# A change to a kernel

A Trainium2 kernel in raw Bass. Each change is traced through the code before it is run; then its result is given, and at the end why.

## The inputs

From the reference program:

~~~python
kernel_name = 'mk_early_fusion_d1_tok_img1024_r4_4797b3'
~~~

The reference program's inputs, by name, type and shape:

~~~text
x: float32 [16, 3, 96, 96]
txt: float32 [16, 128, 256]
L0_tok_W_lin: float32 [256, 768]
L0_tok_b_lin: float32 [256]
L0_tok_class_token: float32 [1, 1, 256]
L0_tok_position_embeddings: float32 [1, 37, 256]
L0_attn_Wq: float32 [256, 256]
L0_attn_Wk: float32 [256, 64]
L0_attn_Wv: float32 [256, 64]
L0_attn_Wo: float32 [256, 256]
L0_ffn_w1: float32 [1024, 256]
L0_ffn_conv_w: float32 [1024, 1, 3]
L0_ffn_conv_b: float32 [1024]
L0_ffn_w2: float32 [256, 1024]
~~~

## The kernel

This version passes the check below. Parts that the changes do not touch are left out, as marked.

~~~python
import numpy as np
from contextlib import ExitStack
import concourse.bass as bass
from concourse import mybir
F32 = mybir.dt.float32
BF16 = mybir.dt.bfloat16
F32R = mybir.dt.float32r
U16 = mybir.dt.uint16
I8 = mybir.dt.int8
ALU = mybir.AluOpType
ACT = mybir.ActivationFunctionType
AX = mybir.AxisListType
B = 16
CH, IMG, PATCH = 3, 96, 16
GRID = IMG // PATCH
NPATCH = GRID * GRID
TXT = 128
SEQ = 1 + NPATCH + TXT
D = 256
HQ, HKV, HD = 16, 4, 16
REP = HQ // HKV
HALF_WINDOW = 32
HID = 1024
# ... lines 24 to 28 left out
PAIRS = B // 2
T = 2 * SEQ
NT = 3
TT = T // NT
KD = D // 128
MH = HID // 128
QB = 30
NB = T // QB
QP = REP * QB
KW = QB + 2 * HALF_WINDOW
SLOTS = 4
GROUPS = [range(g, min(g + SLOTS, NB)) for g in range(0, NB, SLOTS)]
NG = len(GROUPS)
VS = 2 * HD
# ... lines 43 to 45 left out
QK = HKV * HD
QC = REP * QK
QKC = QC + QK
ROW = 2 * QKC + QK
S1 = SEQ - 1
LOADS = 4
PER_LOAD = B // LOADS
LROWS = PER_LOAD * CH * GRID
KP = CH * PATCH * PATCH // 128
NTOK = B * NPATCH
FIRST_TOK = 2 * NPATCH
# ... lines 57 to 63 stand in the diff
SEEN = [[keys_of(t) for t in range(QB * j, QB * (j + 1))] for j in range(NB)]
KEY0 = [min(lo for lo, hi in seen) // 2 * 2 if j < NB // 2 else min(lo for lo, hi in seen) for j, seen in enumerate(SEEN)]
WIDTH = [-(-(max(hi for lo, hi in seen) - k0) // 2) * 2 for seen, k0 in zip(SEEN, KEY0)]
def edges(j):
    lo, hi = max(lo for lo, hi in SEEN[j]) - KEY0[j], min(hi for lo, hi in SEEN[j]) - KEY0[j]
    if lo >= hi:
        return 0, 1, WIDTH[j]
# ... lines 71 to 79 left out
def tok_pieces(s):
    out = []
    for b in range(B):
        lo, hi = max(NPATCH * b, TOK_AT[s]), min(NPATCH * (b + 1), TOK_AT[s + 1])
        if lo < hi:
            t, row = ((0, 1), (1, SEQ - TT + 1))[b % 2]
            out.append((lo - TOK_AT[s], hi - lo, b // 2, t, row + lo - NPATCH * b))
    return out
def tok_tiles(n):
    return [s for s in range(TOKT) if any(p[2] == n for p in tok_pieces(s))]
C_ID = 0
C_REST = 128
C_ROPE = C_REST
# ... lines 93 to 99 stand in the diff
        _a, _b, _step, _w = V_RUNS[-1]
        _gap = KEY0[_j] - KEY0[_j - 1]
        _wide = max(_w, WIDTH[_j])
        if _gap in (0, QB) and (_b - _a == 1 or _gap == _step) and KEY0[_j] + _wide <= T:
            V_RUNS[-1] = (_a, _j + 1, _gap, _wide)
            continue
# ... lines 106 to 108 left out
ORDER = {
# ... lines 110 to 669 left out
    'sp.load_v': (
# ... lines 671 to 679 left out
    'sp.place_k': (
# ... lines 681 to 689 left out
    'sp.store': (
# ... lines 691 to 700 left out
ONCE = {
# ... lines 702 to 714 left out
    'sp.move_tok': (1, 2, 3, 6),
}
def times_of(name):
    if name in ONCE:
        return [(t, k) for k, t in enumerate(ONCE[name])]
    return [(t, (n, k)) for n, row in enumerate(ORDER[name]) for k, t in enumerate(row) if t is not None]
TICKS = sorted({t for name in (*ORDER, *ONCE) for t, _ in times_of(name)})
def due(name):
    at = {}
    for t, item in times_of(name):
        at.setdefault(t, []).append(item)
    return at
def constants():
    c = np.zeros((128, C_END), np.float32)
    c[:, C_ID:C_ID + 128] = np.eye(128, dtype=np.float32)
    for kv in range(HKV):
# ... lines 731 to 739 stand in the diff
    cos, sin = np.cos(ang), np.sin(ang)
    tab = np.zeros((T, 2, HD), np.float32)
    tab[:, 0, 0::2], tab[:, 0, 1::2] = cos, cos
    tab[:, 1, 0::2], tab[:, 1, 1::2] = sin, -sin
    c[0:TT, C_ROPE:C_KVM] = tab.reshape(NT, TT, 2 * HD).transpose(1, 0, 2).reshape(TT, -1)
    q = np.arange(QB)
    masks = np.zeros((QB, MASK_AT[NB]), np.float32)
    for j in range(NB):
        tq, tk = QB * j + q[:, None], KEY0[j] + np.arange(WIDTH[j])[None, :]
        seen = (tq // SEQ == tk // SEQ) & (abs(tq - tk) <= HALF_WINDOW)
        hide = np.where(seen, 0.0, NEG)
        first, cnt, size = edges(j)
        for e in range(cnt):
            at = first if cnt == 1 else e * (WIDTH[j] - size)
            masks[:, MASK_AT[j] + e * size:MASK_AT[j] + (e + 1) * size] = hide[:, at:at + size]
    masks = np.repeat(masks, REP, axis=0)
    bits = (np.ascontiguousarray(masks).view(np.uint32) >> 16).astype(np.uint16)
    return c, bits
def build(nc, x, txt, ident_d, lin_d, pos_d, cls_d, consts, wqk_d, maskbits, wo_d, conv_d, w1, w2, out):
    with ExitStack() as ctx:
        def sb(name, shape, dt=F32):
            return ctx.enter_context(nc.sbuf_tensor(name, shape, dt))
        def sem(name):
            return ctx.enter_context(nc.semaphore(name))
        def sems(name, n):
            return [sem(f"{name}{k}") for k in range(n)]
        def carve(region, offset, rows, shape, dt=F32):
            size = int(np.prod(shape))
            cols = {F32: size, BF16: size // 2, I8: size // 4}[dt]
            view = region[0:rows, offset:offset + cols]
# ... lines 770 to 774 left out
            return view, offset + cols
        cst = sb("cst", [128, C_END])
        ident = cst[:, C_ID:C_ID + 128]
        rope_tab = cst[0:TT, C_ROPE:C_KVM].rearrange("p (t s h) -> p t s h", t=NT, s=2)
        kvmask = cst[:, C_KVM:C_KVM + HKV]
        magic = cst[:, C_MAGIC:C_MAGIC + 1]
# ... lines 781 to 787 left out
        wo_sb = sb("wo_sb", [128, 2, D])
# ... lines 789 to 791 left out
        w2T = sb("w2T", [128, MH, D], BF16)
# ... lines 793 to 797 left out
        raw, at = carve(shared, 0, LROWS, [LOADS, PATCH * IMG])
        srt, at = carve(shared, at, LROWS, [2, GRID, PATCH * PATCH])
        w1n, at = carve(shared, 0, 128, [MH, D])
        w2n, at = carve(shared, at, 128, [2, HID])
        u0, at = carve(shared, 0, 128, [MH, T])
        gm, at = carve(shared, at, 128, [3, T])
        g8, at = carve(shared, at, 128, [MH, T], I8)
        gq, at = carve(shared, at, 128, [MH, T], BF16)
        xn2, at = carve(shared, at, TT, [NT, D])
        kT, at = carve(shared, at, 128, [2, T])
        wn = sb("wn", [128, MH * D + 2 * HID])
        pixT, at = carve(wn, 0, 128, [KP, NTOK])
        at = MH * D + 2 * HID
        th, at = carve(wn, 0, 128, [MH, T])
        fold, at = carve(wn, at, 128, [2, T])
        late = sb("late", [128, MH * D + KP * D])
        w1q, at = carve(late, 0, 128, [MH, D], BF16)
        w2q, at = carve(late, at, 128, [2, HID], BF16)
        wlT, at = carve(late, at, 128, [KP, D])
        u1, at = carve(late, 0, 128, [MH, T])
        us = (u0, u1)
        posb = sb("posb", [POSR, D])
        clsb = sb("clsb", [1, 2, D])
        tokp = sb("tokp", [128, 2, D])
        h = sb("h", [TT, PAIRS, NT, D])
        st1 = sb("st1", [TT, NT, 6])
        mv1 = sb("mv1", [TT, NT, 2])
        ve1 = sb("ve1", [TT, NT])
# ... lines 826 to 831 stand in the diff
        qkr = sb("qkr", [TT, QKC])
        qsp = sb("qsp", [TT, NT, ROW])
        q_hl = [sb(f"q_hl{i}", [128, T, REP]) for i in range(2)]
        kbd = [sb(f"kbd{i}", [128, 2, HKV, T]) for i in range(2)]
        v_rows = [nc.dram_tensor(f"v_rows{i}", (T, QK), F32, kind="Internal").ap() for i in range(2)]
        vw = [sb(f"vw{i}", [KW, NB, VS, HKV]) for i in range(2)]
# ... lines 838 to 843 left out
        ctxP = sb("ctxP", [128, 2, T])
# ... lines 845 to 849 left out
        xT_hi = sb("xT_hi", [128, KD, T])
        xT_lo = sb("xT_lo", [128, KD, T])
        am2 = sb("am2", [TT, 4, NT])
        banks = [ctx.enter_context(nc.psum_tensor(f"bank{k}", [128, 512], F32)) for k in range(8)]
        S_BANKS, C_BANK, N_BANK, F_BANK, Z_BANKS = banks[0:2], *banks[3:6], (banks[6], banks[7], banks[2])
        PIX_BANKS = S_BANKS
        sums = Z_BANKS[1][:, 510:512]
        def xn_bank(n, k):
            return F_BANK if n else (F_BANK, C_BANK)[k]
        def qk_bank(n, t):
            return F_BANK if n else (N_BANK, Z_BANKS[2], F_BANK)[t]
        def q_bank(n, t):
            return F_BANK if n else (N_BANK, Z_BANKS[2], F_BANK)[t]
        def xs_bank(n, k):
            return (Z_BANKS if n < PAIRS - 1 else (F_BANK, N_BANK))[k]
        def up_bank(n, m):
            return Z_BANKS[m % 3] if n < PAIRS - 1 else (*S_BANKS, C_BANK, Z_BANKS[2])[m % 4]
        def down_bank(n, t):
            return Z_BANKS[t] if n < PAIRS - 1 else (*Z_BANKS[0:2], S_BANKS[0])[t]
        def k_bank(n, part):
            return F_BANK if n else (C_BANK, N_BANK)[part]
        ident_in, wlin_in, consts_in, pos_in, cls_in, wqk_in = (sem(s) for s in (
            "ident_in", "wlin_in", "consts_in", "pos_in", "cls_in", "wqk_in"))
        wts_in, w12_in, mask_in = sem("wts_in"), sem("w12_in"), sem("mask_in")
        img_in = sems("img_in", LOADS)
        sorted_v, sorted_a = sem("sorted_v"), sem("sorted_a")
        pix_turned, pix_kept_a, pix_kept_v = sem("pix_turned"), sem("pix_kept_a"), sem("pix_kept_v")
# ... lines 877 to 882 stand in the diff
        tok_summed, tok_kept = sem("tok_summed"), sem("tok_kept")
        w_absed, w_sumall, w_ternary, w_turned, w_kept = (sem(s) for s in (
            "w_absed", "w_sumall", "w_ternary", "w_turned", "w_kept"))
        w_clipped, w_scaled, w_rounded, w_capped = (sem(s) for s in ("w_clipped", "w_scaled", "w_rounded", "w_capped"))
        stats1, aggr1, var1, rstd1, xn_made = (sem(s) for s in ("stats1", "aggr1", "var1", "rstd1", "xn_made"))
        xn_turned, xn_kept = sem("xn_turned"), sem("xn_kept")
        qk_done, qk_kept = sem("qk_done"), sem("qk_kept")
        rope_parts, roped, q_high, q_split = sems("rope_parts", NT), sems("roped", NT), sems("q_high", NT), sems("q_split", NT)
        q_turned, q_kept, k_turned, k_kept = sem("q_turned"), sem("q_kept"), sem("k_turned"), sem("k_kept")
        v_out, v_in, k_in = sem("v_out"), sems("v_in", 2), sems("k_in", 2)
        kbd_zeroed = sem("kbd_zeroed")
        scored, maxed, shifted, exped = sem("scored"), sem("maxed"), sem("shifted"), sem("exped")
        p_turned, p_kept, ctx_done = sem("p_turned"), sem("p_kept"), sem("ctx_done")
        ctx_kept, ctx_turned, sums_inv, ctx_normed = (sem(s) for s in (
            "ctx_kept", "ctx_turned", "sums_inv", "ctx_normed"))
        ctx_picked, sel_kept, wo_done, h1_made = sem("ctx_picked"), sem("sel_kept"), sem("wo_done"), sem("h1_made")
        stats2, aggr2, var2, rstd2, xn2_made = (sem(s) for s in ("stats2", "aggr2", "var2", "rstd2", "xn2_made"))
        max1, clip1, scale1, undo1, x_rounded, xs_made = (sem(s) for s in (
            "max1", "clip1", "scale1", "undo1", "x_rounded", "xs_made"))
        xs_turned, x_high, x_low = sem("xs_turned"), sem("x_high"), sem("x_low")
        up_done, mid_tap, left_tap, conv_done, tanhed, silued = (sem(s) for s in (
            "up_done", "mid_tap", "left_tap", "conv_done", "tanhed", "silued"))
        absed, folded, part_maxed, g_maxed, max_turned, max2, clip2, scale2, undo2 = (sem(s) for s in (
            "absed", "folded", "part_maxed", "g_maxed", "max_turned", "max2", "clip2", "scale2", "undo2"))
        scale_spread, g_scaled, g_kept, down_done, ffn_added = (sem(s) for s in (
            "scale_spread", "g_scaled", "g_kept", "down_done", "ffn_added"))
        stored = sem("stored")
        out_v = out.rearrange("(n b) s d -> n (b s) d", b=2).rearrange("n (t p) d -> n p t d", t=NT)
        txt_v = txt.rearrange("(n b) s d -> b s n d", b=2)
        first2 = SEQ - TT
        txt0 = 1 + NPATCH
        n00 = TT - txt0
        n10 = TT - first2 - txt0
        TXT_PARTS = [
            (txt0, txt0 + 64, 0, 0, 0),
            (txt0 + 64, TT, 0, 0, 64),
            (0, first2, 1, 0, n00),
            (first2 + txt0, TT, 1, 1, 0),
            (0, TT, 2, 1, n10),
        ]
# ... lines 923 to 937 stand in the diff
                eng.wait_ge(tok_in[s], 16 * len(tok_pieces(s)))
        block = ctx.enter_context(nc.Block())
        @block.sync
        def _(sp):
            xv = x.rearrange("b c (hp py) w -> (b c hp) (py w)", py=PATCH)
            def load_img(i):
# ... lines 944 to 949 stand in the diff
                load_img(i)
            def move_tokens(s):
                sp.wait_ge(tok_kept, s + 1)
# ... lines 953 to 960 stand in the diff
                sp.wait_ge(v_ones, 1)
                if n >= 2:
                    sp.wait_ge(ctx_done, NB * (n - 1))
                    sp.wait_ge(v_in[n % 2], V_READ * (n // 2))
                sp.wait_ge(qk_kept, NT * (n + 1))
                rows = v_rows[n % 2]
                sp.dma_start(rows.rearrange("(t p) c -> p t c", p=TT), qk[:, :, QKC:]).then_inc(v_out, 16)
                sp.wait_ge(v_out, 16 * (n + 1))
                for a, b, step, w in V_RUNS:
                    windows = bass.AP(tensor=rows.tensor, offset=rows.offset + KEY0[a] * QK,
                                      ap=[[QK, w], [step * QK, b - a], [1, QK]])
                    sp.dma_start(vw[n % 2][0:w, a:b, 0:HD, :].rearrange("p j h v -> p j (h v)"),
                                 windows).then_inc(v_in[n % 2], 16)
            def place_k(n):
                sp.wait_ge(k_kept, 2 * (n + 1))
                if n == 1:
                    sp.wait_ge(kbd_zeroed, 1)
                else:
                    sp.wait_ge(scored, NB * (n - 1))
                for kv in range(HKV):
                    for at in (HD * kv, QK + HD * kv):
                        sp.dma_start(kbd[n % 2][at:at + HD, :, kv, :], kT[at:at + HD, :, :]).then_inc(k_in[n % 2], 16)
            def store(n):
                if n == PAIRS - 1:
                    for t in range(NT):
                        sp.wait_ge(ffn_added, NT * n + t + 1)
                        sp.dma_start(out_v[n][:, t, :], h[:, n, t, :]).then_inc(stored, 16)
                    return
                sp.wait_ge(ffn_added, NT * (n + 1))
                sp.dma_start(out_v[n], h[:, n, :, :]).then_inc(stored, 16)
            work = {name: due("sp." + name) for name in (
                "load_v", "place_k", "move_tok", "store")}
            for q in TICKS:
                for n, _ in work["load_v"].get(q, ()):
                    load_v(n)
                for n, _ in work["place_k"].get(q, ()):
                    place_k(n)
                for s in work["move_tok"].get(q, ()):
                    move_tokens(s + 1)
                for n, _ in work["store"].get(q, ()):
                    store(n)
# ... lines 1002 to 1007 stand in the diff
            pool.wait_ge(zeroed, 2)
            nc.gpsimd.memset(vw[0][:, :, HD, :], 1.0)
            nc.gpsimd.memset(vw[1][:, :, HD, :], 1.0)
# ... lines 1011 to 1018 stand in the diff
                if n:
                    pool.wait_ge(made, n)
                nc.gpsimd.tensor_tensor(rs[:, :], ve[:, :], half_neg[:, :], ALU.pow).then_inc(done, 1)
            def norm1(n):
                if n:
                    pool.wait_ge(xn_turned, KD * n)
                pool.wait_ge(rstd1, n + 1)
                for t in range(NT):
                    o = nc.gpsimd.tensor_scalar(xn[:, t, :], h[:, n, t, :], mv1[:, t, 0:1], rs1[:, t:t + 1],
                                                ALU.subtract, ALU.mult)
                o.then_inc(xn_made, 1)
            def rope(n, t):
# ... lines 1031 to 1039 left out
                nc.gpsimd.tensor_tensor(rc[:, :].rearrange("p (h d) -> p h d", h=heads), q_v,
                                        rope_tab[:, t, 0, :].unsqueeze(1).to_broadcast([TT, heads, HD]), ALU.mult)
                nc.gpsimd.tensor_tensor(rsn[:, :].rearrange("p (h d) -> p h d", h=heads), q_v,
                                        rope_tab[:, t, 1, :].unsqueeze(1).to_broadcast([TT, heads, HD]),
                                        ALU.mult).then_inc(rope_parts[t], 1)
                pool.wait_ge(rope_parts[t], n + 1)
                for e in range(2):
                    o = nc.gpsimd.tensor_tensor(qkr[:, e::2], rc[:, e::2], rsn[:, 1 - e::2], ALU.add)
# ... lines 1048 to 1054 left out
                nc.gpsimd.tensor_scalar(s_v[:, :, 0, :].bitcast(F32R), r_v, 1.0, 1.0, ALU.mult, ALU.mult)
                nc.gpsimd.tensor_scalar(qsp[:, t, 2 * QKC:].bitcast(F32R), qkr[:, QC:], 1.0, 1.0,
                                        ALU.mult, ALU.mult).then_inc(q_high[t], 1)
# ... lines 1058 to 1060 left out
            def norm2(n):
# ... lines 1062 to 1064 left out
                for t in range(NT):
                    o = nc.gpsimd.tensor_scalar(xn2[:, t, :], h[:, n, t, :], mv2[:, t, 0:1], rs2[:, t:t + 1],
                                                ALU.subtract, ALU.mult)
                o.then_inc(xn2_made, 1)
            def dequant_x(n):
                pool.wait_ge(undo1, n + 1)
                pool.wait_ge(x_rounded, n + 1)
                for t in range(NT):
                    o = nc.gpsimd.tensor_scalar(xn2[:, t, :], xn2[:, t, :], MAGIC, am1[:, 3, t:t + 1],
                                                ALU.subtract, ALU.mult)
# ... lines 1075 to 1083 left out
                    rstd(n, var2, ve2, rs2, xn2_made, rstd2)
                for n, _ in work["norm2"].get(q, ()):
                    norm2(n)
                for n, _ in work["dequant_x"].get(q, ()):
                    dequant_x(n)
                for n, t in work["rope"].get(q, ()):
                    rope(n, t)
# ... lines 1091 to 1099 stand in the diff
                if i >= 2:
                    act.wait_ge(pix_turned, 2 * (i - 1))
# ... lines 1102 to 1114 stand in the diff
            keep_pix(0)
            keep_patch(0)
            act.dma_start(mask_sb[:, :], maskbits).then_inc(mask_in, 16)
            act.dma_start(wo_sb[:, :, :], wo_d).then_inc(wts_in, 16)
            act.dma_start(conv[:, :, :], conv_d).then_inc(wts_in, 16)
            def load_w12():
                act.wait_ge(sorted_a, 3)
# ... lines 1122 to 1124 left out
            def keep_xn(n, k):
# ... lines 1126 to 1128 left out
                nc.scalar.copy(xnT[:, k, :], xn_bank(n, k)[:, 0:T]).then_inc(xn_kept, 1)
            def keep_qk(n, t):
# ... lines 1131 to 1134 left out
                nc.scalar.copy(qk[:, t, :], qk_bank(n, t)[0:TT, 0:QKC + QK]).then_inc(qk_kept, 1)
            def keep_q(n, t):
# ... lines 1137 to 1139 left out
                nc.scalar.copy(q_hl[n % 2][:, t * TT:(t + 1) * TT, :].bitcast(F32R),
                               q_bank(n, t)[:, 0:REP * TT].rearrange("p (r c) -> p c r", r=REP)).then_inc(q_kept, 1)
            def keep_k(n, part):
                act.wait_ge(k_turned, 2 * n + part + 1)
                if n:
# ... lines 1145 to 1148 left out
                    nc.scalar.copy(kT[:, part, :].bitcast(F32R), k_bank(n, part)[:, 0:T]).then_inc(k_kept, 1)
                else:
                    for kv in range(HKV):
                        o = nc.scalar.activation(kbd[0][:, part, kv, :].bitcast(F32R), k_bank(0, part)[:, 0:T], ACT.Copy,
# ... lines 1153 to 1161 left out
            def keep_p(n, j):
# ... lines 1163 to 1166 left out
                nc.scalar.copy(pT[0:WIDTH[j], g % 3, :], S_BANKS[g % 2][0:WIDTH[j], 0:HKV * QP]).then_inc(p_kept, 1)
            def keep_ctx(n, k):
# ... lines 1169 to 1172 left out
                nc.scalar.copy(ctxT[:, 0:len(js) * QP], C_BANK[:, 0:len(js) * QP]).then_inc(ctx_kept, 1)
            def keep_sel(n, k):
# ... lines 1175 to 1178 left out
                at = js[0] * QB
                turned = N_BANK[:, 0:(len(js) + 1) // 2 * QP].rearrange("p (i q c e) -> p e c i q", q=QB, c=2, e=2)
                for odd in range(2):
                    cnt = (len(js) + 1 - odd) // 2
                    for e in range(2):
                        dst = ctxP[QK * e:QK * (e + 1), :, at:at + len(js) * QB].rearrange("p c (j q) -> p c j q", q=QB)
                        o = nc.scalar.copy(dst[:, :, odd::2, :], turned[QK * odd:QK * (odd + 1), e, :, 0:cnt, :])
# ... lines 1186 to 1192 left out
            def high_x(n):
# ... lines 1194 to 1196 left out
                for k in range(KD):
                    o = nc.scalar.copy(xT_hi[:, k, :].bitcast(F32R), xs_bank(n, k)[:, 0:T])
                o.then_inc(x_high, 1)
            def mid(n, m):
# ... lines 1201 to 1203 left out
                elif n:
                    act.wait_ge(tok_summed, TOKT)
                    act.wait_ge(w_kept, 4)
                nc.scalar.activation(us[n % 2][:, m, :], up_bank(n, m)[:, 0:T], ACT.Identity, bias=cb[:, m:m + 1],
# ... lines 1208 to 1218 left out
            def conv_g(n, p):
# ... lines 1220 to 1222 left out
                if n == PAIRS - 1:
                    for k in range(FINE * p, FINE * (p + 1)):
                        act.wait_ge(g_scaled, NP * n + k + 1)
                        piece = slice(HALFC // FINE * k, HALFC // FINE * (k + 1))
                        nc.scalar.copy(gq[:, piece, :], g8[:, piece, :]).then_inc(g_kept, 1)
                else:
                    act.wait_ge(g_scaled, NP * n + p + 1)
                    nc.scalar.copy(gq[:, ms, :], g8[:, ms, :]).then_inc(g_kept, 1)
            def keep_ternary(s):
                act.wait_ge(w_turned, s + 1)
                src = Z_BANKS[s % 2][:, :].bitcast(BF16)
                if s < 2:
                    nc.scalar.copy(w1T[:, s, :].bitcast(F32R), src).then_inc(w_kept, 1)
                else:
                    nc.scalar.copy(w2T[:, :, (s - 2) * 128:(s - 1) * 128],
                                   src.rearrange("p (m d) -> p m d", m=MH)).then_inc(w_kept, 1)
# ... lines 1239 to 1280 left out
        def _(dve):
# ... lines 1282 to 1284 left out
            nc.vector.tensor_scalar(neg_id[:, :].bitcast(F32R), ident[0:QP, 0:QP], -1.0, None,
                                    ALU.mult).then_inc(neg_made, 1)
            def sort_pix_dve(i):
                dve.wait_ge(img_in[i], 16)
                if i >= 2:
                    dve.wait_ge(pix_turned, 2 * (i - 1))
# ... lines 1291 to 1301 stand in the diff
                nc.vector.tensor_reduce(wabs[:, 2 * half + n:2 * half + n + 1], w, axis=AX.XY, op=ALU.add,
                                        apply_absolute_value=True).then_inc(w_absed, 1)
            def ternary(n, part):
                w, tern = ((w1n, w1q), (w2n, w2q))[n]
                if n == 0 and part == 0:
                    dve.wait_ge(w_sumall, 1)
                    nc.vector.tensor_scalar(wstat[:, 0:2], sums, 1.0 / (HID * D), CLIP_MIN,
                                            ALU.mult, ALU.max).then_inc(w_clipped, 1)
                    dve.wait_ge(w_clipped, 1)
                    nc.vector.tensor_scalar(w1s[:, :], wstat[:, 0:1], 1.0, None, ALU.mult)
                    nc.vector.tensor_scalar(w2s[:, :], wstat[:, 1:2], 0.5, None, ALU.mult)
                    nc.vector.reciprocal(wstat[:, 2:4], wstat[:, 0:2]).then_inc(w_scaled, 1)
                if part == 0:
                    dve.wait_ge(w_scaled, 1)
                    nc.vector.tensor_scalar(w[:, :, :], w[:, :, :], wstat[:, 2 + n:3 + n], MAGIC,
                                            ALU.mult, ALU.add).then_inc(w_rounded, 1)
# ... lines 1318 to 1324 left out
            def stats1_of(n):
# ... lines 1326 to 1336 left out
                nc.vector.tensor_scalar(ve1[:, :], mv1[:, :, 1], LN_EPS, None, ALU.add).then_inc(var1, 1)
            def norm1(n):
# ... lines 1339 to 1341 left out
                for t in range(NT):
                    o = nc.vector.tensor_scalar(xn[:, t, :], h[:, n, t, :], mv1[:, t, 0:1], rs1[:, t:t + 1],
                                                ALU.subtract, ALU.mult)
                o.then_inc(xn_made, 1)
            def rope_first(t):
# ... lines 1347 to 1352 left out
                nc.vector.tensor_tensor(rot.rearrange("p (h d) -> p h d", h=heads), q_v,
                                        rope_tab[:, t, 0, :].unsqueeze(1).to_broadcast([TT, heads, HD]), ALU.mult)
                nc.vector.tensor_tensor(swap.rearrange("p (h d) -> p h d", h=heads), q_v,
                                        rope_tab[:, t, 1, :].unsqueeze(1).to_broadcast([TT, heads, HD]),
                                        ALU.mult).then_inc(rope_parts[t], 1)
                dve.wait_ge(rope_parts[t], 1)
                for e in range(2):
                    o = nc.vector.tensor_tensor(both[:, e::2], rot[:, e::2], swap[:, 1 - e::2], ALU.add)
# ... lines 1361 to 1369 left out
            def keep_k_first():
                dve.wait_ge(k_turned, 2)
                for kv in range(HKV):
                    o = nc.vector.tensor_scalar(kbd[0][:, 1, kv, :].bitcast(F32R), k_bank(0, 1)[:, 0:T],
                                                kvmask[:, kv:kv + 1], None, ALU.mult)
                o.then_inc(k_kept, 1)
            def max_s(n, j):
# ... lines 1377 to 1380 left out
                nc.vector.tensor_reduce(mx[:, g % 4, :].bitcast(F32R),
                                        S_BANKS[g % 2][0:QP, 0:HKV * WIDTH[j]].rearrange("p (k c) -> p k c", k=HKV),
                                        axis=AX.X, op=ALU.max).then_inc(maxed, 1)
            def norm(n, k):
                cnt = len(GROUPS[k])
                dve.wait_ge(ctx_turned, NG * n + k + 1)
                src = N_BANK[0:QP, 0:cnt * 128].rearrange("p (c v) -> p c v", v=VS)
                nc.vector.reciprocal(rcp[:, 0:cnt * HKV], src[:, :, HD]).then_inc(sums_inv, 1)
                dve.wait_ge(sums_inv, NG * n + k + 1)
                nc.vector.tensor_tensor(ctxn[:, 0:cnt, :].rearrange("p c (v d) -> p (c v) d", d=HD), src[:, :, 0:HD],
                                        rcp[:, 0:cnt * HKV].unsqueeze(2).to_broadcast([QP, cnt * HKV, HD]),
                                        ALU.mult).then_inc(ctx_normed, 1)
            def add_att(n, t):
                dve.wait_ge(wo_done, NT * n + t + 1)
                nc.vector.tensor_tensor(h[:, n, t, :], N_BANK[0:TT, 0:D], h[:, n, t, :], ALU.add).then_inc(h1_made, 1)
                dve.wait_ge(h1_made, NT * n + t + 1)
                nc.vector.bn_stats(st2[:, t, :], h[:, n, t, :]).then_inc(stats2, 1)
            def var_2(n):
# ... lines 1399 to 1405 left out
                nc.vector.tensor_scalar(ve2[:, :], mv2[:, :, 1], LN_EPS, None, ALU.add).then_inc(var2, 1)
            def norm2(n):
# ... lines 1408 to 1410 left out
                for t in range(NT):
                    o = nc.vector.tensor_scalar(xn2[:, t, :], h[:, n, t, :], mv2[:, t, 0:1], rs2[:, t:t + 1],
                                                ALU.subtract, ALU.mult)
                o.then_inc(xn2_made, 1)
            def quant_x(n):
                dve.wait_ge(undo1, n + 1)
                for t in range(NT):
                    o = nc.vector.tensor_scalar(xn2[:, t, :], xn2[:, t, :], am1[:, 2, t:t + 1], MAGIC, ALU.mult, ALU.add)
                o.then_inc(x_rounded, 1)
                dve.wait_ge(x_rounded, n + 1)
                for t in range(NT):
                    o = nc.vector.tensor_scalar(xn2[:, t, :], xn2[:, t, :], MAGIC, am1[:, 3, t:t + 1],
                                                ALU.subtract, ALU.mult)
                o.then_inc(xs_made, 1)
            def max_x(n):
# ... lines 1426 to 1429 left out
                nc.vector.tensor_reduce(am1[:, 0, :], xn2[:, :, :], axis=AX.X, op=ALU.max,
                                        apply_absolute_value=True).then_inc(max1, 1)
                dve.wait_ge(max1, n + 1)
                nc.vector.tensor_scalar(am1[:, 1, :], am1[:, 0, :], CLIP_MIN, 1.0 / QMAX, ALU.max, ALU.mult).then_inc(clip1, 1)
                dve.wait_ge(clip1, n + 1)
                nc.vector.reciprocal(am1[:, 2, :], am1[:, 1, :]).then_inc(scale1, 1)
                nc.vector.tensor_scalar(am1[:, 3, :], am1[:, 1, :], w1s[0:TT, 0:1], None, ALU.mult).then_inc(undo1, 1)
            def low_x(n):
# ... lines 1438 to 1440 left out
                for k in range(KD):
                    o = nc.vector.tensor_tensor(xT_lo[:, k, :].bitcast(F32R), xs_bank(n, k)[:, 0:T], xT_hi[:, k, :],
                                                ALU.subtract)
                o.then_inc(x_low, 1)
            def left(n, m):
                z_v = up_bank(n, m)[:, 0:T].rearrange("p (b s) -> p b s", b=2)
                u_v = us[n % 2][:, m, :].rearrange("p (b s) -> p b s", b=2)
                dve.wait_ge(mid_tap, MH * n + m + 1)
                nc.vector.scalar_tensor_tensor(out=u_v[:, :, 1:SEQ], in0=z_v[:, :, 0:S1], scalar=cw[:, m, 0:1],
                                               in1=u_v[:, :, 1:SEQ], op0=ALU.mult, op1=ALU.add).then_inc(left_tap, 1)
            def right(n, m):
                z_v = up_bank(n, m)[:, 0:T].rearrange("p (b s) -> p b s", b=2)
                u_v = us[n % 2][:, m, :].rearrange("p (b s) -> p b s", b=2)
                dve.wait_ge(left_tap, MH * n + m + 1)
                nc.vector.scalar_tensor_tensor(out=u_v[:, :, 0:S1], in0=z_v[:, :, 1:SEQ], scalar=cw[:, m, 2:3],
                                               in1=u_v[:, :, 0:S1], op0=ALU.mult, op1=ALU.add).then_inc(conv_done, 1)
            def silu(n, p):
                ms = slice(HALFC * p, HALFC * (p + 1))
                dve.wait_ge(tanhed, NP * n + p + 1)
                nc.vector.scalar_tensor_tensor(out=us[n % 2][:, ms, :], in0=th[:, ms, :], scalar=1.0, in1=us[n % 2][:, ms, :],
                                               op0=ALU.add, op1=ALU.mult).then_inc(silued, 1)
# ... lines 1462 to 1478 left out
            def scale_2(n):
# ... lines 1480 to 1482 left out
                nc.vector.tensor_reduce(am2[:, 0, :], xs_bank(n, 0)[0:TT, 0:NT * 128].rearrange("p (t c) -> p t c", t=NT),
                                        axis=AX.X, op=ALU.max).then_inc(max2, 1)
                dve.wait_ge(max2, n + 1)
                nc.vector.tensor_scalar(am2[:, 1, :], am2[:, 0, :], 2 * CLIP_MIN, 1.0 / QMAX, ALU.max, ALU.mult).then_inc(clip2, 1)
# ... lines 1487 to 1490 left out
                nc.vector.tensor_scalar(am2[:, 3, :], am2[:, 1, :], w2s[0:TT, 0:1], None, ALU.mult).then_inc(undo2, 1)
            def quant_g(n, p):
# ... lines 1493 to 1495 left out
                parts = FINE if n == PAIRS - 1 else 1
                for k in range(parts * p, parts * (p + 1)):
                    ms = slice(HALFC // parts * k, HALFC // parts * (k + 1))
                    nc.vector.tensor_tensor(g8[:, ms, :], us[n % 2][:, ms, :],
                                            xs_bank(n, 1)[:, 0:T].unsqueeze(1).to_broadcast([128, HALFC // parts, T]),
                                            ALU.mult).then_inc(g_scaled, 1)
            def add_ffn(n, t):
# ... lines 1503 to 1505 left out
                nc.vector.scalar_tensor_tensor(out=h[:, n, t, :], in0=down_bank(n, t)[0:TT, 0:D], scalar=am2[:, 3, t:t + 1],
                                               in1=h[:, n, t, :], op0=ALU.mult, op1=ALU.add).then_inc(ffn_added, 1)
# ... lines 1508 to 1559 left out
        def _(pe):
# ... lines 1561 to 1566 left out
            def turn_pix(i):
                pe.wait_ge(sorted_v, i + 1)
                pe.wait_ge(sorted_a, i + 1)
                if i:
                    pe.wait_ge(pix_kept_a, i)
                    pe.wait_ge(pix_kept_v, i)
                for half in range(2):
                    for w in range(GRID):
# ... lines 1575 to 1580 stand in the diff
                pe.wait_ge(pix_kept_a, loads)
# ... lines 1582 to 1600 stand in the diff
                pe.wait_ge(v_ones, 1)
                for half in range(2):
                    o = nc.tensor.matmul(sums, ones[:, :], wabs[:, 2 * half:2 * half + 2], start=(half == 0), stop=(half == 1))
                o.then_inc(w_sumall, 1)
            def turn_ternary(s):
                pe.wait_ge(identb_made, 1)
# ... lines 1607 to 1609 left out
                pe.wait_ge(tok_kept, TOKT)
                dst = Z_BANKS[s % 2][:, :].bitcast(BF16)
                for m in range(MH):
                    src = w1q[:, m, s * 128:(s + 1) * 128] if s < 2 else w2q[:, s - 2, m * 128:(m + 1) * 128]
                    o = nc.tensor.transpose(dst[:, m * 128:(m + 1) * 128], src, identb[:, :])
# ... lines 1615 to 1627 left out
            def project(n, t):
# ... lines 1629 to 1634 left out
                for k in range(KD):
                    o = nc.tensor.matmul(qk_bank(n, t)[0:TT, 0:QKC + QK], xnT[:, k, t * TT:(t + 1) * TT], wqk[:, k, :],
# ... lines 1637 to 1650 left out
            def turn_k(n, part):
# ... lines 1652 to 1660 left out
                at = 2 * QC + QK * part
                for t in range(NT):
                    o = nc.tensor.transpose(k_bank(n, part)[:, t * TT:(t + 1) * TT], qsp[:, t, at:at + 2 * QK], ident[0:TT, 0:TT])
                o.then_inc(k_turned, 1)
            def scores(n, j):
# ... lines 1666 to 1681 left out
                dst = S_BANKS[g % 2][0:QP, 0:HKV * w]
                for part in range(2):
                    nc.tensor.matmul(dst, q_hl[n % 2][:, j * QB:(j + 1) * QB, :].bitcast(F32R),
                                     kbd[n % 2][:, part, :, k0:k0 + w].bitcast(F32R), start=(part == 0), stop=(part == 1))
                first, cnt, size = edges(j)
                hide = mask_v[:, MASK_AT[j]:MASK_AT[j + 1]]
                over = dst.rearrange("p (k c) -> p k c", k=HKV)
                if cnt == 1:
                    over = over[:, :, first:first + size]
                    hide = hide.unsqueeze(1).to_broadcast([QP, HKV, size])
                else:
                    over = bass.AP(tensor=over.tensor, offset=over.offset,
                                   ap=[*over.ap[:-1], [w - size, 2], [1, size]])
                    hide = hide.rearrange("p (e c) -> p e c", e=2).unsqueeze(1).to_broadcast([QP, HKV, 2, size])
                nc.tensor.matmul(over, identb[0:QP, 0:QP], hide,
                                 start=False, stop=True, skip_group_check=True).then_inc(scored, 1)
            def shift(n, j):
# ... lines 1699 to 1701 left out
                nc.tensor.matmul(S_BANKS[g % 2][0:QP, 0:HKV * w], neg_id[:, :].bitcast(F32R),
                                 mx[:, g % 4, :].bitcast(F32R).unsqueeze(2).to_broadcast([QP, HKV, w]),
# ... lines 1704 to 1725 left out
            def turn_ctx(n, k):
# ... lines 1727 to 1732 left out
                if n == PAIRS - 1 and k == NG - 1:
                    keep_clock(C_BANK, 4)
            def select(n, k):
                pe.wait_ge(ctx_normed, NG * n + k + 1)
                cnt = len(GROUPS[k])
                for c in range(0, cnt, 2):
                    src = ctxn[:, c:min(c + 2, cnt), :].rearrange("p c v -> p (c v)")
                    o = nc.tensor.transpose(N_BANK[0:QK * min(2, cnt - c), c // 2 * QP:(c // 2 + 1) * QP], src,
                                            ident[0:QP, 0:QP])
                o.then_inc(ctx_picked, 1)
            def out_proj(n, t):
# ... lines 1744 to 1746 left out
                for c in range(2):
                    o = nc.tensor.matmul(N_BANK[0:TT, 0:D], ctxP[:, c, t * TT:(t + 1) * TT], wo_sb[:, c, :],
                                         start=(c == 0), stop=(c == 1))
                o.then_inc(wo_done, 1)
                if n == PAIRS - 1 and t == NT - 1:
                    keep_clock(C_BANK, 13)
            def turn_xs(n):
                pe.wait_ge(xs_made, n + 1)
                if n == 0:
                    pe.wait_ge(w_kept, 4)
                    pe.wait_ge(tok_kept, TOKT)
                elif n < PAIRS - 1:
# ... lines 1759 to 1764 left out
            def up(n, m):
                banks_free = 3 if n < PAIRS - 1 else 4
                if m < banks_free:
                    pe.wait_ge(x_low, n + 1)
                    if n == PAIRS - 1 and m == 3:
# ... lines 1770 to 1772 left out
                dst = up_bank(n, m)[:, 0:T]
                for k in range(KD):
                    w = w1T[:, k, m * 128:(m + 1) * 128].bitcast(F32R)
                    nc.tensor.matmul(dst, w, xT_hi[:, k, :].bitcast(F32R), start=(k == 0), stop=False)
                    o = nc.tensor.matmul(dst, w, xT_lo[:, k, :].bitcast(F32R), start=False, stop=(k == KD - 1))
                o.then_inc(up_done, 1)
                if n == PAIRS - 1 and m == MH - 1:
                    keep_clock(N_BANK, 34)
            def turn_max(n):
# ... lines 1782 to 1785 left out
                if n >= PAIRS - 2:
                    keep_clock(C_BANK if n == PAIRS - 2 else N_BANK, 5)
            def spread(n):
                pe.wait_ge(scale2, n + 1)
                for t in range(NT):
                    o = nc.tensor.transpose(xs_bank(n, 1)[:, t * TT:(t + 1) * TT], am2[:, 2, t:t + 1].to_broadcast([TT, 128]),
                                            ident[0:TT, 0:TT])
                o.then_inc(scale_spread, 1)
                if n >= PAIRS - 2:
                    keep_clock(C_BANK, 18 if n == PAIRS - 2 else 8)
            def down_last():
                n = PAIRS - 1
                pe.wait_ge(ffn_added, NT * n)
                step = HALFC // FINE
                for k in range(NP * FINE):
                    pe.wait_ge(g_kept, NP * n + k + 1)
                    for t in range(NT):
                        for m in range(step * k, step * (k + 1)):
                            o = nc.tensor.matmul(down_bank(n, t)[0:TT, 0:D], gq[:, m, t * TT:(t + 1) * TT], w2T[:, m, :],
# ... lines 1805 to 1807 left out
            def down(n, t):
                if n == PAIRS - 1:
# ... lines 1810 to 1813 left out
                for m in range(MH):
                    o = nc.tensor.matmul(down_bank(n, t)[0:TT, 0:D], gq[:, m, t * TT:(t + 1) * TT], w2T[:, m, :],
# ... lines 1816 to 1819 left out
            for q in TICKS:
# ... lines 1821 to 1854 left out
                for s in work["patches"].get(q, ()):
                    patch(s + 1)
# ... lines 1857 to 1860 left out
def kernel(**inputs):
    import numpy as _np
    import concourse.bacc as _bacc
    from concourse import mybir as _mybir
    from concourse.bass_utils import run_bass_kernel_spmd as _run
    nc = _bacc.Bacc("TRN2", target_bir_lowering=False, num_devices=1)
    table, masks = constants()
# ... lines 1868 to 1882 stand in the diff
        "wo": inputs["L0_attn_Wo"].reshape(HKV, 2, 2, HD, D).transpose(2, 0, 3, 1, 4).reshape(128, 2, D),
        "conv": _np.concatenate([conv_w, conv_b], axis=1).reshape(MH, 128, 4).transpose(1, 0, 2),
        "w1": inputs["L0_ffn_w1"],
        "w2": inputs["L0_ffn_w2"],
    }
    arrays, args = {}, []
    for name, a in laid_out.items():
        a = _np.ascontiguousarray(a)
        arrays[f"in_{name}"] = a
        args.append(nc.dram_tensor(f"in_{name}", a.shape, _mybir.dt.from_np(a.dtype), kind="ExternalInput").ap())
    out = nc.dram_tensor("out", (B, SEQ, D), F32, kind="ExternalOutput").ap()
# ... lines 1894 to 1896 left out
~~~

## The check

Each version is built for the chip and then run in the instruction-level simulator with its race detector on. The run must end, and the outputs must be finite and agree with the reference within bounds. A version can fail by a data race, a semaphore race, a deadlock, NaN or inf, wrong values, a read of memory that it has not written, or a refusal by the build. The simulator fills memory that was never written with NaN and refuses most reads of bytes that still belong to an earlier tile. The race detector takes semaphore waits and drains, with what follows from them, as order. Queue order serves between TensorE's matmuls and transposes, except in the row-tile case below; on another engine it does not order a compute instruction's write after an earlier compute instruction's read, whatever the distance. It also counts as data races, when nothing orders them, two engines on one PSUM bank and 32-partition quadrant, reads included; two matmuls from different row tiles of one tiling mode into one bank and quadrant; and two Pool instructions in which different Q7 cores both read or both write the same 16 partitions, the cores being counted from each operand's start partition. A wait on an engine's compute instruction covers its earlier compute instructions. Most reads of SBUF or PSUM bytes last written under another tensor's name are refused, padding included.

## Change 1, to the kernel above

~~~diff
--- before.py
+++ after.py
@@ -57,7 +57,9 @@
 REST_TOK = (NTOK - FIRST_TOK) // 4
 TOK_AT = (0, *(FIRST_TOK + REST_TOK * k for k in range(5)))
 TOKT = len(TOK_AT) - 1
-POSR = NPATCH + 1
+POSR = 48
+SECOND = SEQ - (T // 3)
+OWN = SECOND + 1 + NPATCH
 def keys_of(t):
     lo = t // SEQ * SEQ
     return max(t - HALF_WINDOW, lo), min(t + HALF_WINDOW + 1, lo + SEQ)
@@ -93,7 +95,9 @@
 C_KVM = C_ROPE + NT * 2 * HD
 C_MAGIC = C_KVM + HKV
 C_HOT = C_MAGIC + 1
-C_END = C_HOT + 128 + NPATCH
+C_OWN = C_HOT + 128 + NPATCH
+C_IN2 = C_OWN + OWN
+C_END = C_IN2 + 1
 V_RUNS = []
 for _j in range(NB):
     if V_RUNS:
@@ -731,9 +735,14 @@
         for part in range(2):
             c[QK * part + HD * kv:QK * part + HD * (kv + 1), C_KVM + kv] = 1.0
     c[:, C_MAGIC] = MAGIC
-    at = np.arange(C_END - C_HOT)
+    at = np.arange(C_OWN - C_HOT)
     c[at % NPATCH, C_HOT + at] = 1.0
-    c[NPATCH, C_HOT:C_END] = 1.0
+    c[NPATCH, C_HOT:C_OWN] = 1.0
+    for row in (0, SECOND):
+        c[NPATCH + 1:NPATCH + 3, C_OWN + row] = 1.0
+        c[np.arange(NPATCH), C_OWN + row + 1 + np.arange(NPATCH)] = 1.0
+        c[NPATCH, C_OWN + row + 1:C_OWN + row + 1 + NPATCH] = 1.0
+    c[SECOND:OWN, C_IN2] = 1.0
     inv = (1.0 / 10000.0 ** (np.arange(0, HD, 2, dtype=np.float32) / np.float32(HD))).astype(np.float32)
     pos = (np.arange(T) % SEQ).astype(np.float32)
     ang = (pos[:, None] * inv).astype(np.float32)
@@ -826,6 +835,7 @@
         rs1 = sb("rs1", [TT, NT])
         xn = sb("xn", [TT, NT, D])
         xnT = sb("xnT", [128, KD, T])
+        pix0 = xnT[:, :, :].rearrange("p k t -> p (k t)")[:, 0:KP * OWN].rearrange("p (k c) -> p k c", k=KP)
         qk = sb("qk", [TT, NT, QKC + QK])
         rc = sb("rc", [TT, QKC])
         rsn = sb("rsn", [TT, QKC])
@@ -877,6 +887,8 @@
         txt_first, txt_rest = sem("txt_first"), sem("txt_rest")
         tok_in = sems("tok_in", TOKT)
         cls_made, cls_moved = sem("cls_made"), sem("cls_moved")
+        own_zeroed, rows_zeroed, own_a, own_v, own_added = (sem(s) for s in (
+            "own_zeroed", "rows_zeroed", "own_a", "own_v", "own_added"))
         zeroed, v_ones = sem("zeroed"), sem("v_ones")
         warm_made = sem("warm_made")
         identb_made, neg_made = sem("identb_made"), sem("neg_made")
@@ -923,15 +935,24 @@
         def sort_pix(i, lo, hi):
             src = raw[:, i, :].rearrange("p (y w x) -> p w y x", y=PATCH, w=GRID)[:, lo:hi]
             return srt[:, i % 2, lo:hi, :].rearrange("p w (y x) -> p w y x", y=PATCH), src
-        def pix_of(i, half, c):
+        def pix_of(i, half, c, first, cnt):
             per = PER_LOAD * NPATCH
-            dst = pixT[:, 2 * c + half, per * i:per * (i + 1)].rearrange("p (b y w) -> p w b y", b=PER_LOAD, y=GRID)
+            k = 2 * c + half
+            if first == 0 and i == 0:
+                at = pix0[:, k, 1:2]
+                dst = bass.AP(tensor=at.tensor, offset=at.offset, ap=[at.ap[0], [1, GRID], [SECOND, cnt], [GRID, GRID]])
+            else:
+                at = per * i + NPATCH * first
+                dst = pixT[:, k, at:at + cnt * NPATCH].rearrange("p (b y w) -> p w b y", b=cnt, y=GRID)
             src = PIX_BANKS[half][:, 0:GRID * LROWS]
-            return dst, src.rearrange("p (w b c y) -> p c w b y", w=GRID, b=PER_LOAD, c=CH)[:, c]
+            return dst, src.rearrange("p (w b c y) -> p c w b y", w=GRID, b=PER_LOAD, c=CH)[:, c, :, first:first + cnt]
         def wait_inputs(eng, n):
-            eng.wait_ge(txt_first, 16 * len(TXT_PARTS))
-            if n:
-                eng.wait_ge(txt_rest, 16 * len(TXT_PARTS))
+            if n == 0:
+                eng.wait_ge(txt_first, 16 * len(TXT_PARTS))
+                eng.wait_ge(tok_kept, 1)
+                eng.wait_ge(own_added, 1)
+                return
+            eng.wait_ge(txt_rest, 16 * len(TXT_PARTS))
             eng.wait_ge(cls_made, 1)
             eng.wait_ge(cls_moved, 16)
             for s in tok_tiles(n):
@@ -944,6 +965,7 @@
                 sp.dma_start(raw[:, i, :], xv[LROWS * i:LROWS * (i + 1), :]).then_inc(img_in[i], 16)
             load_img(0)
             sp.dma_start(wlT[:, :, :], lin_d).then_inc(wlin_in, 16)
+            sp.wait_ge(rows_zeroed, 1)
             for p0, p1, t, b, r0 in TXT_PARTS:
                 sp.dma_start(h[p0:p1, 0, t, :], txt_v[b, r0:r0 + p1 - p0, 0, :]).then_inc(txt_first, 16)
             for i in range(1, LOADS):
@@ -953,8 +975,7 @@
                 for r, cnt, n, t, row in tok_pieces(s):
                     sp.dma_start(h[row:row + cnt, n, t, :], tokp[r:r + cnt, s % 2, :]).then_inc(tok_in[s], 16)
             sp.wait_ge(cls_made, 1)
-            sp.dma_start(h[first2:first2 + 1, :, 1, :], h[0:1, :, 0, :]).then_inc(cls_moved, 16)
-            move_tokens(0)
+            sp.dma_start(h[first2:first2 + 1, 1:PAIRS, 1, :], h[0:1, 1:PAIRS, 0, :]).then_inc(cls_moved, 16)
             for p0, p1, t, b, r0 in TXT_PARTS:
                 sp.dma_start(h[p0:p1, 1:PAIRS, t, :], txt_v[b, r0:r0 + p1 - p0, 1:PAIRS, :]).then_inc(txt_rest, 16)
             def load_v(n):
@@ -1002,6 +1023,8 @@
             sp.wait_ge(stored, 16 * (PAIRS - 1 + NT))
         @block.gpsimd
         def _(pool):
+            nc.gpsimd.memset(h[:, 0, 1, :], 0.0).then_inc(rows_zeroed, 1)
+            nc.gpsimd.memset(pix0, 0.0).then_inc(own_zeroed, 1)
             nc.gpsimd.memset(half_neg[:, :], -0.5).then_inc(zeroed, 1)
             nc.gpsimd.memset(vw[0][:, :, :, :], 0.0)
             nc.gpsimd.memset(vw[1][:, :, :, :], 0.0).then_inc(zeroed, 1)
@@ -1011,8 +1034,8 @@
             nc.gpsimd.memset(ones[:, :], 1.0).then_inc(v_ones, 1)
             nc.gpsimd.memset(kbd[1][:, :, :, :], 0.0).then_inc(kbd_zeroed, 1)
             pool.wait_ge(cls_in, 16)
-            nc.gpsimd.tensor_tensor(h[0:1, :, 0, :], clsb[:, 0:1, :].to_broadcast([1, PAIRS, D]),
-                                    clsb[:, 1:2, :].to_broadcast([1, PAIRS, D]), ALU.add).then_inc(cls_made, 1)
+            nc.gpsimd.tensor_tensor(h[0:1, 1:PAIRS, 0, :], clsb[:, 0:1, :].to_broadcast([1, PAIRS - 1, D]),
+                                    clsb[:, 1:2, :].to_broadcast([1, PAIRS - 1, D]), ALU.add).then_inc(cls_made, 1)
             pool.wait_ge(consts_in, 16)
             def rstd(n, var, ve, rs, made, done):
                 pool.wait_ge(var, n + 1)
@@ -1091,9 +1114,9 @@
         @block.scalar
         def _(act):
             act.dma_start(cst[:, 0:C_REST], ident_d).then_inc(ident_in, 16)
+            act.dma_start(cst[:, C_REST:C_END], consts).then_inc(consts_in, 16)
             act.dma_start(posb[:, :], pos_d).then_inc(pos_in, 16)
             act.dma_start(clsb[:, :, :], cls_d).then_inc(cls_in, 16)
-            act.dma_start(cst[:, C_REST:C_END], consts).then_inc(consts_in, 16)
             act.dma_start(wqk[:, :, :], wqk_d).then_inc(wqk_in, 16)
             def sort_pix_act(i):
                 act.wait_ge(img_in[i], 16)
@@ -1102,13 +1125,23 @@
                 nc.scalar.copy(*sort_pix(i, GRID // 2, GRID)).then_inc(sorted_a, 1)
             def keep_pix(i):
                 act.wait_ge(pix_turned, 2 * i + 1)
+                own = 0
+                if i == 0:
+                    own = 2
+                    act.wait_ge(own_zeroed, 1)
+                    for c in range(CH):
+                        o = nc.scalar.copy(*pix_of(0, 0, c, 0, own))
+                    o.then_inc(own_a, 1)
                 for c in range(CH):
-                    o = nc.scalar.copy(*pix_of(i, 0, c))
+                    o = nc.scalar.copy(*pix_of(i, 0, c, own, PER_LOAD - own))
                 o.then_inc(pix_kept_a, 1)
             def keep_patch(s):
                 rows = TOK_AT[s + 1] - TOK_AT[s]
                 act.wait_ge(tok_summed, s + 1)
-                if s >= 2:
+                if s == 0:
+                    nc.scalar.copy(h[0:NPATCH + 1, 0, 0, :], Z_BANKS[0][0:NPATCH + 1, 0:D]).then_inc(tok_kept, 1)
+                    return
+                if s >= 3:
                     act.wait_ge(tok_in[s - 2], 16 * len(tok_pieces(s - 2)))
                 nc.scalar.copy(tokp[0:rows, s % 2, :], Z_BANKS[s % 2][0:rows, 0:D]).then_inc(tok_kept, 1)
             sort_pix_act(0)
@@ -1291,11 +1324,23 @@
                 nc.vector.tensor_copy(*sort_pix(i, 0, GRID // 2)).then_inc(sorted_v, 1)
             def keep_pix(i):
                 dve.wait_ge(pix_turned, 2 * i + 2)
+                own = 0
+                if i == 0:
+                    own = 2
+                    dve.wait_ge(own_zeroed, 1)
+                    for c in range(CH):
+                        o = nc.vector.tensor_copy(*pix_of(0, 1, c, 0, own))
+                    o.then_inc(own_v, 1)
                 for c in range(CH):
-                    o = nc.vector.tensor_copy(*pix_of(i, 1, c))
+                    o = nc.vector.tensor_copy(*pix_of(i, 1, c, own, PER_LOAD - own))
                 o.then_inc(pix_kept_v, 1)
             sort_pix_dve(0)
             keep_pix(0)
+            dve.wait_ge(tok_kept, 1)
+            dve.wait_ge(consts_in, 16)
+            dve.wait_ge(txt_first, 16 * len(TXT_PARTS))
+            nc.vector.scalar_tensor_tensor(h[0:OWN, 0, 1, :], Z_BANKS[0][0:OWN, 0:D], cst[0:OWN, C_IN2:C_IN2 + 1],
+                                           h[0:OWN, 0, 1, :], ALU.mult, ALU.add).then_inc(own_added, 1)
             def abs_w(n, half):
                 dve.wait_ge(w12_in, 32)
                 w = w1n[:, half * (MH // 2):(half + 1) * (MH // 2), :] if n == 0 else w2n[:, half:half + 1, :]
@@ -1575,6 +1620,16 @@
                         o = nc.tensor.transpose(PIX_BANKS[half][:, w * LROWS:(w + 1) * LROWS],
                                                 srt[:, i % 2, w, half * 128:(half + 1) * 128], ident[0:LROWS, 0:LROWS])
                     o.then_inc(pix_turned, 1)
+            def first_patch():
+                pe.wait_ge(own_a, 1)
+                pe.wait_ge(own_v, 1)
+                dst = Z_BANKS[0][0:OWN, 0:D]
+                for k in range(KP):
+                    nc.tensor.matmul(dst, pix0[:, k, :], wlT[:, k, :], start=(k == 0), stop=False)
+                pe.wait_ge(consts_in, 16)
+                pe.wait_ge(pos_in, 16)
+                nc.tensor.matmul(dst, cst[0:POSR, C_OWN:C_OWN + OWN], posb[:, :],
+                                 start=False, stop=True).then_inc(tok_summed, 1)
             def patch(s):
                 lo, hi = TOK_AT[s], TOK_AT[s + 1]
                 loads = -(-hi // (PER_LOAD * NPATCH))
@@ -1582,19 +1637,18 @@
                 pe.wait_ge(pix_kept_v, loads)
                 if s >= 2:
                     pe.wait_ge(tok_kept, s - 1)
+                if s == 2:
+                    pe.wait_ge(own_added, 1)
                 dst = Z_BANKS[s % 2][0:hi - lo, 0:D]
                 for k in range(KP):
                     nc.tensor.matmul(dst, pixT[:, k, lo:hi], wlT[:, k, :], start=(k == 0), stop=False)
-                if s == 0:
-                    pe.wait_ge(consts_in, 16)
-                    pe.wait_ge(pos_in, 16)
                 shift = C_HOT + lo % NPATCH
                 nc.tensor.matmul(dst, cst[0:POSR, shift:shift + hi - lo], posb[:, :],
                                  start=False, stop=True).then_inc(tok_summed, 1)
             turn_pix(0)
             keep_clock(C_BANK, 5)
             pe.wait_ge(wlin_in, 16)
-            patch(0)
+            first_patch()
             keep_clock(C_BANK, 4)
             def sum_weights():
                 pe.wait_ge(w_absed, 4)
@@ -1868,15 +1922,17 @@
     wq = inputs["L0_attn_Wq"].reshape(KD, 128, HKV, REP, HD).transpose(1, 0, 3, 2, 4).reshape(128, KD, QC)
     wk = inputs["L0_attn_Wk"].reshape(KD, 128, QK).transpose(1, 0, 2)
     wv = inputs["L0_attn_Wv"].reshape(KD, 128, HKV, HD).transpose(1, 0, 3, 2).reshape(128, KD, QK)
-    pos = inputs["L0_tok_position_embeddings"].reshape(POSR, D)
+    pos = inputs["L0_tok_position_embeddings"].reshape(NPATCH + 1, D)
+    token = inputs["L0_tok_class_token"].reshape(1, D)
     conv_w, conv_b = inputs["L0_ffn_conv_w"].reshape(HID, 3), inputs["L0_ffn_conv_b"].reshape(HID, 1)
     laid_out = {
         "x": inputs["x"],
         "txt": inputs["txt"],
         "ident": table[:, 0:C_REST],
         "lin": inputs["L0_tok_W_lin"].reshape(D, KP, 128).transpose(2, 1, 0),
-        "pos": _np.concatenate([pos[1:], inputs["L0_tok_b_lin"].reshape(1, D)]),
-        "cls": _np.concatenate([inputs["L0_tok_class_token"].reshape(1, 1, D), pos[0].reshape(1, 1, D)], axis=1),
+        "pos": _np.concatenate([pos[1:], inputs["L0_tok_b_lin"].reshape(1, D), token, pos[0:1],
+                                _np.zeros((POSR - NPATCH - 3, D), pos.dtype)]),
+        "cls": _np.concatenate([token, pos[0:1]]).reshape(1, 2, D),
         "consts": table[:, C_REST:C_END],
         "wqk": _np.concatenate([wq, wk, wv], axis=2),
         "masks": masks,
~~~

### Trace

1. Hunks in order.
 - Constants: POSR 37→48, SECOND, OWN.
 - C_OWN and C_IN2 columns added, C_END grows; `constants()` fills them.
 - `pix0`, a view on xnT.
 - Five semaphores: own_zeroed, rows_zeroed, own_a, own_v, own_added.
 - `pix_of` gains first and cnt; `wait_inputs` splits on n.
 - SP: waits rows_zeroed; the class move covers pairs 1 to 7; `move_tokens(0)` removed.
 - Pool: memsets of h[:, 0, 1, :] and pix0; class sum for pairs 1 to 7.
 - ACT: consts DMA issued earlier; `keep_pix` in two parts; `keep_patch(0)` writes h.
 - DVE: `keep_pix` in two parts; a scalar_tensor_tensor into h.
 - PE: `first_patch`; `patch(2)` waits own_added.
 - Host: pos has 48 rows, the expression for cls is rewritten.

2. Numbers. SEQ = 165, T = 330, TT = 110, SECOND = 55, OWN = 92, FIRST_TOK = 72, TOK_AT = 0, 72, 198, 324, 450, 576, TOKT = 5, KP = 6, LROWS = 72. In h for pair 0, tile 0 holds class 0 in row 0, patches in 1..36 and text in 37..109. Tile 1 holds text of sequence 0 in rows 0..54, class 1 in row 55, patches in 56..91 and text in 92..109. The layout of OWN fits.

3. Constants. C_HOT has 164 columns as before, and rows 37..47 stay zero there, so the nine padding rows of pos and the token rows add nothing in `patch(s)`. pos has 36 − 1 + 1 rows of positions (pos[1:] is 36), bias at row 36, token at 37, pos[0] at 38, then 48 − 39 = 9 zero rows: 48. In C_OWN, columns 0 and 55 select rows 37 and 38, giving token + pos[0] without the bias. Columns 1..36 and 56..91 select their own position plus row 36. C_IN2 is 1 in rows 55..91. The cst growth is 93 columns, 372 bytes; the total cannot be formed with allocations left out. About 130 semaphores can be counted in the printed names, under the 256 on the core, of which some are reserved.

4. pix0 shape. xnT has 2·330 = 660 columns, and 6·92 = 552 are used. The destination AP starts at column 1 of slice k, with steps 1 (w), 55 (b, count 2) and 6 (y). Image 0, y = 5, w = 5 lands in column 36; image 1's last lands in 1 + 55 + 35 = 91. Partition is dim 0 only, as the SBUF page requires. The source `[:, c, :, first:first + cnt]` on "p c w b y" gives p, w, b, y, the same order. Both sides are fp32 with three free dims.

5. Are pixT columns 0..71 ever read now? Load 0 writes pixT from 0 + 36·2 = 72 with cnt 2, up to 143. `patch(1)` reads 72..197 and needs loads = ceil(198/144) = 2, waiting for both pix_kept at 2. `patch(4)` reads 450..575 and waits for 4. Load 1 has first 0 but i = 1, so it takes the else branch at 144. Nothing printed reads below 72.

6. pix0 writes. Pool memset increments own_zeroed; ACT and DVE both wait on it before their copies. ACT writes even k slices and DVE odd ones. `first_patch` waits own_a and own_v, each attached to the last of three copies, so every column of all six slices is written, the rest being zeros. The bytes carry the name xnT throughout. Could `keep_xn` overwrite them early? It writes xnT, and its opening wait lines are left out. xn_turned comes from PE transposes that need xn, which needs stats on h, hence `wait_inputs(…, 0)` and tok_kept ≥ 1, which follows `first_patch`. The data dependence itself puts the overwrite afterwards.

7. PIX banks. ACT reads bank 0 after pix_turned 2i+1 while PE may write bank 1; DVE reads bank 1 after 2i+2. `turn_pix(1)` waits pix_kept_a and pix_kept_v ≥ 1, which are attached after the second set of copies. Dropping patch(0)'s waits on pix_kept loses nothing there.

8. `first_patch` writes Z_BANKS[0] (bank 6), rows 0..91, six matmuls with K = 128 and one with K = 48, start only on k = 0. consts_in and pos_in are awaited before the last. Operands start at partition 0. Row 0 receives 0 + token + pos, and rows 37..54 receive exact zeros, so no NaN for the DVE multiply.

9. Who reads bank 6? ACT copies rows 0..36 after tok_summed ≥ 1 and raises tok_kept. DVE reads rows 0..91 after tok_kept ≥ 1, so the two reads, which the PSUM page calls a collision in the same quadrant, do not overlap. PE next writes bank 6 in `patch(2)`, after tok_kept ≥ 1 and own_added ≥ 1. `patch(1)` writes bank 7. `patch(3)` waits tok_kept ≥ 2, the reader of bank 7. `turn_ternary` and `turn_xs(0)` wait for all five tok_kept, and keep_patch(2) follows patch(2), which follows own_added. Closed.

10. DVE operand check: in0 in PSUM, in1 in SBUF, a [92, 1] scalar in SBUF, all starting at partition 0. There is one PSUM input and one SBUF tensor input, so the two-SBUF-input hang does not arise. The positional order matches the order of the keywords used in `left`. The fp32 output goes to SBUF.

11. h tile 1 of pair 0. Pool zeroes rows 0..109; SP waits rows_zeroed before any text DMA; five DMAs raise txt_first to 80. DVE waits 80, then rows 0..54 become 0·Z + text and rows 55..91 become Z + 0. Rows 92..109 are not in its range. The order memset → SP wait → DMA → DVE wait covers rows 55..91 as well. Every row read is written under the name h. DVE's in-place read and write are one instruction.

12. h tile 0 of pair 0. ACT writes rows 0..36, DMA rows 37..109: disjoint. Pool's class write and SP's class move now use pairs 1..7, and neither touches pair 0. All Pool operands start at partition 0, so cores match.

13. `wait_inputs(eng, 0)` waits txt_first, tok_kept 1 and own_added 1: tile 0 rows, tile 1 rows and tile 2 text are covered. For n ≥ 1, txt_rest, class and the tok_in of tiles s ≥ 1 are awaited; no piece of pair 1 or later lies below token 72, so tok_in[0], now never raised, is never awaited there. In `keep_patch`, s = 3 waits tok_in[1] and s = 4 waits tok_in[2]. Slot 0 of tokp is first used by s = 2, slot 1 by s = 1, so s = 2 needs no wait. SP's scheduled calls are `move_tokens(s + 1)` for s = 0..3, giving 1..4.

14. Deadlock? Pool's first two memsets wait on nothing. SP then issues text, then images 1..3. ACT issues ident, consts, pos and cls before waiting. DVE after keep_pix(0) needs tok_kept 1, from ACT, from PE's `first_patch`, which needs own_v, raised by DVE before that wait. wlin_in is issued before SP's wait. PE's wait for own_added is at patch(2), and DVE's chain up to own_added depends only on `first_patch`. No cycle.

15. Moving the consts DMA changes only the order of independent DMAs with separate semaphores. `sum_weights` and `keep_clock` are partly left out, but the printed lines of this change add nothing to their banks.

16. Weighing. No fault was found. The riskiest access is DVE's read of bank 6 with its update of h[0:92, 0, 1, :]; it is closed by `dve.wait_ge(tok_kept, 1)`, the txt_first wait and `if s == 2: pe.wait_ge(own_added, 1)`. The residual doubt is in left-out lines, such as a hidden wait on tok_in[0] or the space total. The forecast is a pass.

Verdict before the run: it passes the check (chance of passing: 88 in 100).

### Result

The version passed the check.

## Why change 1 passed

A near version failed with a data race:

~~~text
PsumBankConflict: PSUM bank conflict (core 0): DVE READ(bank6) and the earlier Activation READ(bank6) both use PSUM bank 6, partitions 0-31, and nothing orders them: the earlier instruction is Activation instruction #13 and engine DVE is only synchronized with Activation instructions through #9.
Prior Instruction I-761 : ACT TensorCopy wait:S[tok_summed]>=1 out=[dt.float32@h_set:[[6144, 37], [1, 256]]] in=[dt.float32@bank6_set:[[512, 37], [1, 256]]]  update:S[tok_kept]++1
[cut]
~~~

From that version to this one:

~~~diff
--- before.py
+++ after.py
@@ -1337,5 +1337,5 @@
             sort_pix_dve(0)
             keep_pix(0)
-            dve.wait_ge(tok_summed, 1)
+            dve.wait_ge(tok_kept, 1)
             dve.wait_ge(consts_in, 16)
             dve.wait_ge(txt_first, 16 * len(TXT_PARTS))
~~~

The place most easily broken is bank 6. `first_patch` writes rows 0..91 of `Z_BANKS[0]`. `keep_patch(0)` on ACT then reads rows 0..36, and DVE's `scalar_tensor_tensor` reads rows 0..91, so both use quadrants 0 and 1. Both are reads, but the check counts two engines on one bank and quadrant as a race, and the PSUM page of the Trainium skill reports `PSUM_COLLISION` for ScalarE-read with VectorE-read as well.

The line that keeps it right is `dve.wait_ge(tok_kept, 1)`. `tok_kept` is raised by the ACT copy itself, so DVE reads only after ACT has finished. The near version waited on `tok_summed` instead. PE raises that at the end of `first_patch`, which proves the product is ready and says nothing of ACT's read. The message names the pair: the ACT copy with `in=[dt.float32@bank6_set:[[512, 37], [1, 256]]]` and DVE's read of bank 6, partitions 0-31. DVE knew ACT only through #9, likely an earlier copy covered by PE's wait on `own_a`, while the copy is #13.

The next PE write to bank 6, in `patch(2)`, waits for `tok_kept` ≥ 1 and `own_added` ≥ 1, so both reads are over.

On a chip. No chip run of this version is shown, and a pass in the simulator leaves that open.

The trace in hindsight. The forecast was right. Step 9 decided it: it named the two reads of bank 6 and the wait on `tok_kept` between them. Step 14 is false in "DVE's chain up to own_added depends only on `first_patch`": DVE also waits for `own_zeroed`, `consts_in` ≥ 16 and `txt_first` ≥ 80, and that last one rests on SP and on Pool's `rows_zeroed`. None of these depends on `own_added`, so there is still no cycle. Step 6 argued round the left-out opening wait of `keep_xn`, and step 3 could not form the space total; the pass settles both for the build and the simulator, as it does the doubt in step 16 about a hidden wait on `tok_in[0]`.

To carry over. When a change gives a PSUM result a second reader on another engine in the same bank and quadrant, check that one reader is ordered after the other's own completion, not just the producer's, and that the bank's next writer is ordered after both, by waits or what follows from them.
